# A change to a kernel

A Trainium2 kernel in raw Bass. Each change is traced through the code before it is run; then its result is given, and at the end why.

## The inputs

From the reference program:

~~~python
kernel_name = 'mk_dlrm_tower_d1_rec_r8_3a6094'
~~~

The reference program's inputs, by name, type and shape:

~~~text
r_dense_features: float32 [512, 128]
ids: int32 [512, 26]
tbl_0: float32 [1000, 128]
tbl_1: float32 [125000, 128]
tbl_2: float32 [12500, 128]
tbl_3: float32 [12500, 128]
tbl_4: float32 [1000, 128]
tbl_5: float32 [12500, 128]
tbl_6: float32 [1250, 128]
tbl_7: float32 [1000, 128]
tbl_8: float32 [1000, 128]
tbl_9: float32 [1250, 128]
tbl_10: float32 [1000, 128]
tbl_11: float32 [1250, 128]
tbl_12: float32 [1250, 128]
tbl_13: float32 [12500, 128]
tbl_14: float32 [12500, 128]
tbl_15: float32 [12500, 128]
tbl_16: float32 [1000, 128]
tbl_17: float32 [1250, 128]
tbl_18: float32 [1000, 128]
tbl_19: float32 [1000, 128]
tbl_20: float32 [1250, 128]
tbl_21: float32 [1250, 128]
tbl_22: float32 [1000, 128]
tbl_23: float32 [1250, 128]
tbl_24: float32 [1000, 128]
tbl_25: float32 [1000, 128]
W_top1: float32 [607, 512]
b_top1: float32 [512]
W_top2: float32 [512, 256]
b_top2: float32 [256]
W_top3: float32 [256, 1]
~~~

## The kernel

This version passes the check below.

~~~python
import concourse.bass as bass
from concourse import mybir
from contextlib import ExitStack
B, F, D = 512, 26, 128
P = 128
TILES = B // P
H1, H2 = 512, 256
VOCAB = 1000
MATCHED = [0, 4, 7, 8, 16, 18, 19, 22, 24]
GATHERED = [f for f in range(F) if f not in MATCHED]
NM, NG = len(MATCHED), len(GATHERED)
NV = F + 1
SLOT_VECTORS = [0] + [1 + f for f in MATCHED] + [1 + f for f in GATHERED]
G0 = 1 + NM
SLOTS = 32
ROWS = 8
TP = VOCAB // ROWS
MASKS = 8
CA = 13
NA1, NA2 = NV - 1, NV - 1 - CA
PAIRS1 = CA * NA1
PAIRS = PAIRS1 + (NV - 1 - CA) * NA2
KC = 4
KP = -(-PAIRS // KC)
GJ = 8
GROUPS = [list(range(NG))[i:i + 4] for i in range(0, NG, 4)]
C_BATCHES = [(0, 8), (8, 13), (13, 21), (21, 26)]
def pair_rows():
    out = []
    for c in range(NV - 1):
        for a in range(c + 1, NV):
            n = c * NA1 + a - 1 if c < CA else PAIRS1 + (c - CA) * NA2 + a - CA - 1
            u, v = sorted((SLOT_VECTORS[c], SLOT_VECTORS[a]))
            row = D + v - 1 if u == 0 else D + F + (u - 1) * F - u * (u - 1) // 2 + v - u - 1
            out.append((n // KP, n % KP, row))
    return out
def program(nc, dense, ids, ids_row, tables, w1p, w1, b1, w2, b2, w3, out):
    fp32, f32r, i32 = mybir.dt.float32, mybir.dt.float32r, mybir.dt.int32
    ALU, ACT = mybir.AluOpType, mybir.ActivationFunctionType
    ctx = ExitStack()
    with ctx:
        def sb(name, shape, dt=fp32):
            return ctx.enter_context(nc.sbuf_tensor(name, shape, dt))
        def ps(name, shape):
            return ctx.enter_context(nc.psum_tensor(name, shape, fp32))
        def sem(name):
            return ctx.enter_context(nc.semaphore(name))
        ident = sb("ident", [P, P])
        row_no = sb("row_no", [TP, ROWS])
        idx = sb("idx", [P, TILES, F], i32)
        idsb = sb("idsb", [TP, NM, B], i32)
        raw = sb("raw", [TP, 2, ROWS * D])
        hi = [sb(f"hi{i}", [TP, ROWS * D], f32r) for i in range(2)]
        lo = [sb(f"lo{i}", [TP, ROWS * D], f32r) for i in range(2)]
        mask = [sb(f"mask{i}", [TP, B], f32r) for i in range(MASKS)]
        rows = sb("rows", [P, TILES, NG, D])
        dense_sb = sb("dense_sb", [P, TILES, D])
        embT = sb("embT", [P, B, SLOTS])
        denseT = sb("denseT", [P, TILES, 4, P // 4])
        gram = sb("gram", [P, NV - 1, P // 4])
        pairs = sb("pairs", [P, KC * KP])
        pairsT = sb("pairsT", [KP, KC, P])
        w1_sb = sb("w1_sb", [P, KC, H1])
        w1a = sb("w1a", [P, H1])
        w1b = sb("w1b", [P, H1])
        w1d = sb("w1d", [P, H1])
        w2_sb = sb("w2_sb", [P, H1 // P, H2])
        w3_sb = sb("w3_sb", [P, H2 // P])
        b1_sb = sb("b1_sb", [P, H1 // P])
        b2_sb = sb("b2_sb", [P, H2 // P])
        h1 = sb("h1", [P, H1 // P, P])
        h2 = sb("h2", [P, H2 // P, P])
        y = sb("y", [1, B])
        bank = ps("bank", [P, 2, 512])
        wide = ps("wide", [P, 2, GJ, P])
        h1_ps = ps("h1_ps", [P, H1 // P, P])
        h2_ps = ps("h2_ps", [P, 4, P])
        ids_in = sem("ids_in")
        idsb_in = [sem(f"idsb_in{m}") for m in range(NM)]
        raw_in = [sem("raw_in0"), sem("raw_in1")]
        dense_in = sem("dense_in")
        w1_in = sem("w1_in")
        w_in = sem("w_in")
        rows_in = [[sem(f"rows_in{t}_{g}") for g in range(len(GROUPS))] for t in range(TILES)]
        ident_zero = sem("ident_zero")
        ident_ready = sem("ident_ready")
        row_no_ready = sem("row_no_ready")
        spare_ready = sem("spare_ready")
        w1d_ready = sem("w1d_ready")
        hi_ready = sem("hi_ready")
        lo_ready = sem("lo_ready")
        mask_ready = sem("mask_ready")
        mask_used = sem("mask_used")
        bank_full = sem("bank_full")
        bank_moved = [sem("bank_moved0"), sem("bank_moved1")]
        wide_full = sem("wide_full")
        wide_moved = [sem("wide_moved0"), sem("wide_moved1")]
        h1_full = sem("h1_full")
        h1_moved = sem("h1_moved")
        h2_full = sem("h2_full")
        h2_moved = sem("h2_moved")
        y_full = sem("y_full")
        y_moved = sem("y_moved")
        out_done = sem("out_done")
        steps = [("dense", 0, 0)] + [("match", m, 0) for m in range(NM)]
        back = [[("turn", 0)], [("turn", 1)], [("turn", 2), ("turn", 3)], [("pairsT", 0), ("layer1", 0)],
                [("layer2", 0), ("layer3", 0)]]
        for t in range(TILES):
            for g in range(len(GROUPS)):
                steps.append(("fields", t, g))
                if t:
                    steps += [(kind, t - 1, k) for kind, k in back[g]] if g < len(back) else []
            if t:
                for part in back[len(GROUPS):]:
                    steps += [(kind, t - 1, k) for kind, k in part]
            steps += [("gram", t, k) for k in range(P // 4 // GJ)]
        for part in back:
            steps += [(kind, TILES - 1, k) for kind, k in part]
        BANK = ("dense", "match", "fields", "pairsT")
        WIDE = ("gram", "turn")
        bank_steps = [s for s in steps if s[0] in BANK]
        wide_steps = [s for s in steps if s[0] in WIDE]
        def bank_no(step):
            return bank_steps.index(step)
        def wide_no(step):
            return wide_steps.index(step)
        def wait_bank_moved(eng, n):
            eng.wait_ge(bank_moved[n % 2], n // 2 + 1)
        def wait_wide_moved(eng, n):
            eng.wait_ge(wide_moved[n % 2], 2 * (n // 2 + 1))
        def wait_bank_full(eng, step):
            if step[0] == "match":
                eng.wait_ge(mask_used, ROWS * (step[1] + 1))
            else:
                eng.wait_ge(bank_full, [s for s in bank_steps if s[0] != "match"].index(step) + 1)
        def fields_move(t, g):
            group = GROUPS[g]
            n = bank_no(("fields", t, g)) % 2
            dst = embT[:, t * P:(t + 1) * P, G0 + group[0]:G0 + group[0] + len(group)].rearrange("p b f -> p f b")
            return dst, bank[:, n, 0:len(group) * P].rearrange("p (f b) -> p f b", b=P)
        def gram_moves(t, k):
            n = wide_no(("gram", t, k)) % 2
            out = []
            for s in range(4):
                q = slice(SLOTS * s, SLOTS * (s + 1))
                src = wide[q, n, :, 0:4 * (NV - 1)].rearrange("p j (s c) -> p c j s", s=4)[:, :, :, s]
                out.append((gram[q, :, k * GJ:(k + 1) * GJ], src))
            return out
        def turn_moves(t, k):
            n = wide_no(("turn", t, k)) % 2
            c0, c1 = C_BATCHES[k]
            a0, na, at = (1, NA1, c0 * NA1) if c0 < CA else (CA + 1, NA2, PAIRS1 + (c0 - CA) * NA2)
            out = []
            for s in range(4):
                dst = pairs[32 * s:32 * (s + 1), at:at + (c1 - c0) * na].rearrange("p (c a) -> p c a", a=na)
                out.append((dst, wide[0:32, n, 0:c1 - c0, SLOTS * s + a0:SLOTS * s + NV]))
            return out
        block = ctx.enter_context(nc.Block())
        @block.sync
        def _(sp):
            sp.dma_start(idx[:, :, :], ids.rearrange("(t p) f -> p t f", p=P)).then_inc(ids_in, 16)
            for m, f in enumerate(MATCHED):
                if m >= 2:
                    sp.wait_ge(hi_ready, m - 1)
                    sp.wait_ge(lo_ready, m - 1)
                table = tables[f].rearrange("(p r) d -> p (r d)", r=ROWS)
                full = TP // 16 * 16
                sp.dma_start(raw[0:full, m % 2, :], table[0:full, :]).then_inc(raw_in[m % 2], 16)
                sp.dma_start(raw[full:TP, m % 2, :], table[full:TP, :]).then_inc(raw_in[m % 2], 16)
                if m == 0:
                    sp.dma_start(dense_sb[:, :, :], dense.rearrange("(t p) d -> p t d", p=P)).then_inc(dense_in, 16)
            sp.dma_start(w1_sb[:, :, :], w1p.rearrange("p (k n) -> p k n", k=KC)).then_inc(w_in, 16)
            sp.dma_start(w1a[:, :], w1[0:D, :]).then_inc(w1_in, 16)
            sp.dma_start(w1b[:, :], w1[D + F + F * (F - 1) // 2:, :]).then_inc(w1_in, 16)
            sp.dma_start(w2_sb[:, :, :], w2.rearrange("(k p) n -> p k n", p=P)).then_inc(w_in, 16)
            with nc.allow_non_contiguous_dma(reason="small vectors laid on partitions"):
                sp.dma_start(w3_sb[:, :], w3.rearrange("(k p) o -> p (k o)", p=P)).then_inc(w_in, 16)
                sp.dma_start(b1_sb[:, :], b1.rearrange("(k p) -> p k", p=P)).then_inc(w_in, 16)
                sp.dma_start(b2_sb[:, :], b2.rearrange("(k p) -> p k", p=P)).then_inc(w_in, 16)
            sp.wait_ge(y_moved, TILES)
            sp.dma_start(out.rearrange("b o -> o b"), y[:, :]).then_inc(out_done, 16)
            sp.wait_ge(out_done, 16)
        @block.gpsimd
        def _(pool):
            nc.gpsimd.iota(row_no[:, :], pattern=[[1, ROWS]], base=0, channel_multiplier=ROWS,
                           allow_small_or_imprecise_dtypes=True).then_inc(row_no_ready, 1)
            nc.gpsimd.memset(ident[:, :], 0.0).then_inc(ident_zero, 1)
            pool.wait_ge(ident_zero, 1)
            nc.gpsimd.affine_select(out=ident[:, :], in_=ident[:, :], compare_op=ALU.not_equal, fill=1.0, base=0,
                                    pattern=[[-1, P]], channel_multiplier=1).then_inc(ident_ready, 1)
            pool.wait_ge(ids_in, 16)
            for t in range(TILES):
                for g, group in enumerate(GROUPS):
                    for n in group:
                        f = GATHERED[n]
                        pool.indirect_dma_start(
                            out=rows[:, t, n, :], out_offset=None, in_=tables[f],
                            in_offset=bass.IndirectOffsetOnAxis(ap=idx[:, t, f:f + 1], axis=0),
                        ).then_inc(rows_in[t][g], 16)
        @block.scalar
        def _(act):
            for m, f in enumerate(MATCHED):
                act.dma_start(idsb[:, m, :], ids_row[m:m + 1, :].to_broadcast([TP, B])).then_inc(idsb_in[m], 16)
            def split(m):
                act.wait_ge(raw_in[m % 2], 32 * (m // 2 + 1))
                if m >= 2:
                    act.wait_ge(mask_used, ROWS * (m - 1))
                nc.scalar.activation(hi[m % 2][:, :], raw[:, m % 2, :], ACT.Copy).then_inc(hi_ready, 1)
            def move_bank(step, dst, src):
                n = bank_no(step)
                wait_bank_full(act, step)
                nc.scalar.activation(dst, src, ACT.Copy).then_inc(bank_moved[n % 2], 1)
            def move_wide(step, pieces, share=1):
                n = wide_no(step)
                act.wait_ge(wide_full, n + 1)
                for dst, src in pieces:
                    last = nc.scalar.activation(dst, src, ACT.Copy)
                last.then_inc(wide_moved[n % 2], share)
            split(0)
            for kind, t, k in steps:
                step = (kind, t, k)
                if kind == "dense":
                    src = bank[:, bank_no(step) % 2, :]
                    wait_bank_full(act, step)
                    nc.scalar.activation(denseT[:, :, :, :], src.rearrange("p (t j s) -> p t s j", s=4, t=TILES),
                                         ACT.Copy)
                    move_bank(step, embT[:, :, 0], src)
                elif kind == "match":
                    if t + 1 < NM:
                        split(t + 1)
                    move_bank(step, embT[:, :, 1 + t], bank[:, bank_no(step) % 2, :])
                elif kind == "fields" and bank_no(step) % 2 == 0:
                    dst, src = fields_move(t, k)
                    move_bank(step, dst, src)
                elif kind == "gram":
                    move_wide(step, gram_moves(t, k)[0:2])
                elif kind == "turn" and k % 2 == 0:
                    move_wide(step, turn_moves(t, k), 2)
                elif kind == "layer1":
                    act.wait_ge(h1_full, t + 1)
                    if t == 0:
                        act.wait_ge(w_in, 16 * 5)
                    for o in range(H1 // P):
                        last = nc.scalar.activation(h1[:, o, :], h1_ps[:, o, :], ACT.Relu, bias=b1_sb[:, o:o + 1])
                    last.then_inc(h1_moved, 1)
        @block.vector
        def _(dve):
            def masks(m):
                dve.wait_ge(idsb_in[m], 16)
                for r in range(ROWS):
                    n = m * ROWS + r
                    if n >= MASKS:
                        dve.wait_ge(mask_used, n - MASKS + 1)
                    nc.vector.tensor_scalar(mask[n % MASKS][:, :], idsb[:, m, :], row_no[:, r:r + 1], None,
                                            ALU.is_equal).then_inc(mask_ready, 1)
            def split(m):
                dve.wait_ge(hi_ready, m + 1)
                if m >= 2:
                    dve.wait_ge(mask_used, ROWS * (m - 1))
                nc.vector.tensor_tensor(lo[m % 2][:, :], raw[:, m % 2, :], hi[m % 2][:, :].bitcast(fp32),
                                        ALU.subtract).then_inc(lo_ready, 1)
            def move_bank(step, dst, src):
                n = bank_no(step)
                wait_bank_full(dve, step)
                nc.vector.tensor_copy(dst, src).then_inc(bank_moved[n % 2], 1)
            def move_wide(step, pieces, share=1):
                n = wide_no(step)
                dve.wait_ge(wide_full, n + 1)
                for dst, src in pieces:
                    last = nc.vector.tensor_copy(dst, src)
                last.then_inc(wide_moved[n % 2], share)
            nc.vector.memset(embT[:, :, NV:SLOTS], 0.0).then_inc(spare_ready, 1)
            if KC * KP > PAIRS:
                nc.vector.memset(pairs[:, PAIRS:KC * KP], 0.0).then_inc(spare_ready, 1)
            dve.wait_ge(row_no_ready, 1)
            for kind, t, k in steps:
                step = (kind, t, k)
                if kind == "match":
                    split(t)
                    masks(t)
                elif kind == "fields":
                    if t == 0 and k == 0:
                        dve.wait_ge(w1_in, 32)
                        nc.vector.tensor_tensor(w1d[:, :], w1a[:, :], w1b[:, :], ALU.add).then_inc(w1d_ready, 1)
                    if bank_no(step) % 2 == 1:
                        dst, src = fields_move(t, k)
                        move_bank(step, dst, src)
                elif kind == "gram":
                    move_wide(step, gram_moves(t, k)[2:4])
                elif kind == "turn" and k % 2 == 1:
                    move_wide(step, turn_moves(t, k), 2)
                elif kind == "pairsT":
                    move_bank(step, pairsT[:, :, :],
                              bank[0:KP, bank_no(step) % 2, :].rearrange("p (k b) -> p k b", b=P))
                elif kind == "layer2":
                    dve.wait_ge(h2_full, t + 1)
                    if t == 0:
                        dve.wait_ge(w_in, 16 * 5)
                    for o in range(H2 // P):
                        last = nc.vector.tensor_scalar(h2[:, o, :], h2_ps[:, o, :], b2_sb[:, o:o + 1], 0.0, ALU.add,
                                                       ALU.max)
                    last.then_inc(h2_moved, 1)
                elif kind == "layer3":
                    dve.wait_ge(y_full, t + 1)
                    nc.vector.tensor_copy(y[:, t * P:(t + 1) * P].rearrange("o (j s) -> o s j", s=4),
                                          h2_ps[0:1, 2, :].rearrange("o (s j) -> o s j", s=4)).then_inc(y_moved, 1)
        @block.tensor
        def _(pe):
            def bank_turn(step):
                n = bank_no(step)
                if n >= 2:
                    wait_bank_moved(pe, n - 2)
                return n % 2
            def wide_turn(step):
                n = wide_no(step)
                if n >= 2:
                    wait_wide_moved(pe, n - 2)
                return n % 2
            for kind, t, k in steps:
                step = (kind, t, k)
                if kind == "dense":
                    pe.wait_ge(ident_ready, 1)
                    pe.wait_ge(dense_in, 16)
                    n = bank_turn(step)
                    for i in range(TILES):
                        last = nc.tensor.transpose(bank[:, n, i * P:(i + 1) * P], dense_sb[:, i, :], ident[:, :])
                    last.then_inc(bank_full, 1)
                elif kind == "match":
                    n = bank_turn(step)
                    pe.wait_ge(lo_ready, t + 1)
                    for r in range(ROWS):
                        pe.wait_ge(mask_ready, t * ROWS + r + 1)
                        m = mask[(t * ROWS + r) % MASKS][:, :]
                        nc.tensor.matmul(bank[:, n, :], hi[t % 2][:, r * D:(r + 1) * D], m,
                                         start=(r == 0), stop=False)
                        last = nc.tensor.matmul(bank[:, n, :], lo[t % 2][:, r * D:(r + 1) * D], m,
                                                start=False, stop=(r == ROWS - 1))
                        last.then_inc(mask_used, 1)
                elif kind == "fields":
                    pe.wait_ge(rows_in[t][k], 16 * len(GROUPS[k]))
                    n = bank_turn(step)
                    for i, g in enumerate(GROUPS[k]):
                        last = nc.tensor.transpose(bank[:, n, i * P:(i + 1) * P], rows[:, t, g, :], ident[:, :])
                    last.then_inc(bank_full, 1)
                elif kind == "gram":
                    if k == 0:
                        u = bank_no(("fields", t, len(GROUPS) - 1))
                        wait_bank_moved(pe, u)
                        wait_bank_moved(pe, u - 1)
                        if t == 0:
                            pe.wait_ge(spare_ready, 1)
                    n = wide_turn(step)
                    for j in range(GJ):
                        b = t * P + 4 * (k * GJ + j)
                        last = nc.tensor.matmul(wide[:, n, j, 0:4 * (NV - 1)],
                                                embT[:, b:b + 4, :].rearrange("p s a -> p (s a)"),
                                                embT[:, b:b + 4, 0:NV - 1], start=True, stop=True)
                    last.then_inc(wide_full, 1)
                elif kind == "turn":
                    if k == 0:
                        u = wide_no(("gram", t, P // 4 // GJ - 1))
                        wait_wide_moved(pe, u)
                        wait_wide_moved(pe, u - 1)
                    n = wide_turn(step)
                    c0, c1 = C_BATCHES[k]
                    for c in range(c0, c1):
                        last = nc.tensor.transpose(wide[0:32, n, c - c0, :], gram[:, c, :], ident[:, :])
                    last.then_inc(wide_full, 1)
                elif kind == "pairsT":
                    u = wide_no(("turn", t, len(C_BATCHES) - 1))
                    wait_wide_moved(pe, u)
                    wait_wide_moved(pe, u - 1)
                    if t == 0:
                        pe.wait_ge(spare_ready, 2)
                    n = bank_turn(step)
                    for i in range(KC):
                        last = nc.tensor.transpose(bank[0:KP, n, i * P:(i + 1) * P], pairs[:, i * KP:(i + 1) * KP],
                                                   ident[:, :])
                    last.then_inc(bank_full, 1)
                elif kind == "layer1":
                    wait_bank_moved(pe, bank_no(("pairsT", t, 0)))
                    if t == 0:
                        pe.wait_ge(w_in, 16 * 5)
                        pe.wait_ge(w1d_ready, 1)
                    else:
                        pe.wait_ge(h1_moved, t)
                    x = denseT[:, t, :, :].rearrange("p s j -> p (s j)")
                    for o in range(H1 // P):
                        cols = slice(o * P, (o + 1) * P)
                        nc.tensor.matmul(h1_ps[:, o, :], w1d[:, cols], x, start=True, stop=False)
                        for i in range(KC):
                            last = nc.tensor.matmul(h1_ps[:, o, :], w1_sb[0:KP, i, cols], pairsT[:, i, :],
                                                    start=False, stop=(i == KC - 1))
                    last.then_inc(h1_full, 1)
                elif kind == "layer2":
                    pe.wait_ge(h1_moved, t + 1)
                    if t:
                        pe.wait_ge(y_moved, t)
                    for o in range(H2 // P):
                        for i in range(H1 // P):
                            last = nc.tensor.matmul(h2_ps[:, o, :], w2_sb[:, i, o * P:(o + 1) * P], h1[:, i, :],
                                                    start=(i == 0), stop=(i == H1 // P - 1))
                    last.then_inc(h2_full, 1)
                elif kind == "layer3":
                    pe.wait_ge(h2_moved, t + 1)
                    for i in range(H2 // P):
                        last = nc.tensor.matmul(h2_ps[0:1, 2, :], w3_sb[:, i:i + 1], h2[:, i, :],
                                                start=(i == 0), stop=(i == H2 // P - 1))
                    last.then_inc(y_full, 1)
def kernel(**inputs):
    import numpy as np
    import concourse.bacc as bacc
    from concourse import mybir
    from concourse.bass_utils import run_bass_kernel_spmd as run
    nc = bacc.Bacc("TRN2", target_bir_lowering=False, num_devices=1)
    data = {name: np.ascontiguousarray(a) for name, a in inputs.items()}
    data["ids_row"] = np.ascontiguousarray(data["ids"].T[MATCHED])
    w1p = np.zeros((P, KC, H1), data["W_top1"].dtype)
    chunk, part, row = (list(x) for x in zip(*pair_rows()))
    w1p[part, chunk] = data["W_top1"][row]
    data["w1p"] = w1p.reshape(P, KC * H1)
    arrays, h = {}, {}
    for name, a in data.items():
        arrays[name + "_in"] = a
        h[name] = nc.dram_tensor(name + "_in", a.shape, mybir.dt.from_np(a.dtype), kind="ExternalInput").ap()
    out = nc.dram_tensor("y_out", (B, 1), mybir.dt.float32, kind="ExternalOutput").ap()
    program(nc, h["r_dense_features"], h["ids"], h["ids_row"], [h[f"tbl_{f}"] for f in range(F)], h["w1p"],
            h["W_top1"], h["b_top1"], h["W_top2"], h["b_top2"], h["W_top3"], out)
    r = run(nc, [arrays], core_ids=[0])
    return r.results[0]["y_out"]
~~~

## The check

Each version is built for the chip and then run in the instruction-level simulator with its race detector on. The run must end, and the outputs must be finite and agree with the reference within bounds. A version can fail by a data race, a semaphore race, a deadlock, NaN or inf, wrong values, a read of memory that it has not written, or a refusal by the build. The simulator fills memory that was never written with NaN and refuses most reads of bytes that still belong to an earlier tile.

## Change 1, to the kernel above

~~~diff
--- before.py
+++ after.py
@@ -6,7 +6,7 @@
 TILES = B // P
 H1, H2 = 512, 256
 VOCAB = 1000
-MATCHED = [0, 4, 7, 8, 16, 18, 19, 22, 24]
+MATCHED = [0, 4, 7, 8, 16, 18, 19]
 GATHERED = [f for f in range(F) if f not in MATCHED]
 NM, NG = len(MATCHED), len(GATHERED)
 NV = F + 1
@@ -16,25 +16,28 @@
 ROWS = 8
 TP = VOCAB // ROWS
 MASKS = 8
-CA = 13
-NA1, NA2 = NV - 1, NV - 1 - CA
-PAIRS1 = CA * NA1
-PAIRS = PAIRS1 + (NV - 1 - CA) * NA2
-KC = 4
-KP = -(-PAIRS // KC)
-GJ = 8
+HALF = NV // 2
+MERGED = HALF + 1
+KC = -(-MERGED // 4)
+KX = [len(range(x, MERGED, 4)) for x in range(4)]
+KROWS = [SLOTS * min(4, MERGED - 4 * g) for g in range(KC)]
 GROUPS = [list(range(NG))[i:i + 4] for i in range(0, NG, 4)]
-C_BATCHES = [(0, 8), (8, 13), (13, 21), (21, 26)]
+NJ = P // 4
+BATCHES = [[(j, j + 16) for j in range(0, NJ, 16)]] * (TILES - 1) + [[(j, j + 8) for j in range(0, NJ, 8)]]
+def serves_itself(k, a):
+    return 1 <= a - k <= HALF
 def pair_rows():
     out = []
-    for c in range(NV - 1):
-        for a in range(c + 1, NV):
-            n = c * NA1 + a - 1 if c < CA else PAIRS1 + (c - CA) * NA2 + a - CA - 1
-            u, v = sorted((SLOT_VECTORS[c], SLOT_VECTORS[a]))
-            row = D + v - 1 if u == 0 else D + F + (u - 1) * F - u * (u - 1) // 2 + v - u - 1
-            out.append((n // KP, n % KP, row))
+    for k in range(MERGED):
+        for a in range(NV):
+            c = k if serves_itself(k, a) else k + HALF + 1
+            if c < NV and c != a:
+                u, v = sorted((SLOT_VECTORS[c], SLOT_VECTORS[a]))
+                row = D + v - 1 if u == 0 else D + F + (u - 1) * F - u * (u - 1) // 2 + v - u - 1
+                out.append((k // 4, SLOTS * (k % 4) + a, row))
+    assert len({row for _, _, row in out}) == len(out) == NV * (NV - 1) // 2
     return out
-def program(nc, dense, ids, ids_row, tables, w1p, w1, b1, w2, b2, w3, out):
+def program(nc, dense, ids, ids_row, tables, w1p, w1, own_rows, b1, w2, b2, w3, out):
     fp32, f32r, i32 = mybir.dt.float32, mybir.dt.float32r, mybir.dt.int32
     ALU, ACT = mybir.AluOpType, mybir.ActivationFunctionType
     ctx = ExitStack()
@@ -48,7 +51,7 @@
         ident = sb("ident", [P, P])
         row_no = sb("row_no", [TP, ROWS])
         idx = sb("idx", [P, TILES, F], i32)
-        idsb = sb("idsb", [TP, NM, B], i32)
+        idsb = sb("idsb", [P, NM, B], i32)
         raw = sb("raw", [TP, 2, ROWS * D])
         hi = [sb(f"hi{i}", [TP, ROWS * D], f32r) for i in range(2)]
         lo = [sb(f"lo{i}", [TP, ROWS * D], f32r) for i in range(2)]
@@ -57,9 +60,8 @@
         dense_sb = sb("dense_sb", [P, TILES, D])
         embT = sb("embT", [P, B, SLOTS])
         denseT = sb("denseT", [P, TILES, 4, P // 4])
-        gram = sb("gram", [P, NV - 1, P // 4])
-        pairs = sb("pairs", [P, KC * KP])
-        pairsT = sb("pairsT", [KP, KC, P])
+        own = sb("own", [P, KC], i32)
+        pairsT = [sb(f"pairsT{i}", [P, KC, 4, NJ]) for i in range(2)]
         w1_sb = sb("w1_sb", [P, KC, H1])
         w1a = sb("w1a", [P, H1])
         w1b = sb("w1b", [P, H1])
@@ -72,11 +74,10 @@
         h2 = sb("h2", [P, H2 // P, P])
         y = sb("y", [1, B])
         bank = ps("bank", [P, 2, 512])
-        wide = ps("wide", [P, 2, GJ, P])
-        h1_ps = ps("h1_ps", [P, H1 // P, P])
-        h2_ps = ps("h2_ps", [P, 4, P])
+        wide = ps("wide", [P, 16, P])
+        acc = [ps(f"acc{i}", [P, 4, P]) for i in range(2)]
         ids_in = sem("ids_in")
-        idsb_in = [sem(f"idsb_in{m}") for m in range(NM)]
+        idsb_in = [sem("idsb_in0"), sem("idsb_in1")]
         raw_in = [sem("raw_in0"), sem("raw_in1")]
         dense_in = sem("dense_in")
         w1_in = sem("w1_in")
@@ -94,40 +95,40 @@
         bank_full = sem("bank_full")
         bank_moved = [sem("bank_moved0"), sem("bank_moved1")]
         wide_full = sem("wide_full")
-        wide_moved = [sem("wide_moved0"), sem("wide_moved1")]
+        base_copied = sem("base_copied")
+        wide_moved = sem("wide_moved")
         h1_full = sem("h1_full")
-        h1_moved = sem("h1_moved")
+        h1_moved = [sem("h1_moved0"), sem("h1_moved1")]
         h2_full = sem("h2_full")
-        h2_moved = sem("h2_moved")
+        h2_moved = [sem("h2_moved0"), sem("h2_moved1")]
         y_full = sem("y_full")
         y_moved = sem("y_moved")
         out_done = sem("out_done")
         steps = [("dense", 0, 0)] + [("match", m, 0) for m in range(NM)]
-        back = [[("turn", 0)], [("turn", 1)], [("turn", 2), ("turn", 3)], [("pairsT", 0), ("layer1", 0)],
-                [("layer2", 0), ("layer3", 0)]]
+        LG, LT = len(GROUPS), TILES - 1
+        between = {}
+        for t in range(1, LT):
+            between["gram", t, 0] = [("layer1", t - 1, 0)]
+            between["gram", t, 1] = [("layer2", t - 1, 0)]
+            between["fields", t + 1, 0] = [("layer3", t - 1, 0)]
+        between["gram", 0, 0] = [("fields", 1, g) for g in range(3)]
+        between["fields", LT, 0].append(("layer1", LT - 1, 0))
+        between["fields", LT, 1] = [("layer2", LT - 1, 0)]
+        between["fields", LT, 2] = [("layer3", LT - 1, 0)]
         for t in range(TILES):
-            for g in range(len(GROUPS)):
-                steps.append(("fields", t, g))
-                if t:
-                    steps += [(kind, t - 1, k) for kind, k in back[g]] if g < len(back) else []
-            if t:
-                for part in back[len(GROUPS):]:
-                    steps += [(kind, t - 1, k) for kind, k in part]
-            steps += [("gram", t, k) for k in range(P // 4 // GJ)]
-        for part in back:
-            steps += [(kind, TILES - 1, k) for kind, k in part]
-        BANK = ("dense", "match", "fields", "pairsT")
-        WIDE = ("gram", "turn")
+            for step in [("fields", t, g) for g in range(LG)] + [("gram", t, n) for n in range(len(BATCHES[t]))]:
+                steps += [] if step in steps else [step]
+                steps += between.get(step, [])
+        steps += [("layer1", LT, 0), ("layer2", LT, 0), ("layer3", LT, 0)]
+        BANK = ("dense", "match", "fields")
         bank_steps = [s for s in steps if s[0] in BANK]
-        wide_steps = [s for s in steps if s[0] in WIDE]
+        wide_steps = [s for s in steps if s[0] == "gram"]
         def bank_no(step):
             return bank_steps.index(step)
         def wide_no(step):
             return wide_steps.index(step)
         def wait_bank_moved(eng, n):
             eng.wait_ge(bank_moved[n % 2], n // 2 + 1)
-        def wait_wide_moved(eng, n):
-            eng.wait_ge(wide_moved[n % 2], 2 * (n // 2 + 1))
         def wait_bank_full(eng, step):
             if step[0] == "match":
                 eng.wait_ge(mask_used, ROWS * (step[1] + 1))
@@ -138,23 +139,13 @@
             n = bank_no(("fields", t, g)) % 2
             dst = embT[:, t * P:(t + 1) * P, G0 + group[0]:G0 + group[0] + len(group)].rearrange("p b f -> p f b")
             return dst, bank[:, n, 0:len(group) * P].rearrange("p (f b) -> p f b", b=P)
-        def gram_moves(t, k):
-            n = wide_no(("gram", t, k)) % 2
-            out = []
-            for s in range(4):
-                q = slice(SLOTS * s, SLOTS * (s + 1))
-                src = wide[q, n, :, 0:4 * (NV - 1)].rearrange("p j (s c) -> p c j s", s=4)[:, :, :, s]
-                out.append((gram[q, :, k * GJ:(k + 1) * GJ], src))
-            return out
-        def turn_moves(t, k):
-            n = wide_no(("turn", t, k)) % 2
-            c0, c1 = C_BATCHES[k]
-            a0, na, at = (1, NA1, c0 * NA1) if c0 < CA else (CA + 1, NA2, PAIRS1 + (c0 - CA) * NA2)
-            out = []
-            for s in range(4):
-                dst = pairs[32 * s:32 * (s + 1), at:at + (c1 - c0) * na].rearrange("p (c a) -> p c a", a=na)
-                out.append((dst, wide[0:32, n, 0:c1 - c0, SLOTS * s + a0:SLOTS * s + NV]))
-            return out
+        def merged(t, n, s, x, first):
+            j0, j1 = BATCHES[t][n]
+            at = j0 % 16
+            dst = pairsT[t % 2][SLOTS * x:SLOTS * (x + 1), 0:KX[x], s, j0:j1]
+            c = NV * s + first + x
+            src = wide[SLOTS * s:SLOTS * (s + 1), at:at + j1 - j0, c:c + 4 * KX[x] - 3:4].rearrange("p j g -> p g j")
+            return dst, src
         block = ctx.enter_context(nc.Block())
         @block.sync
         def _(sp):
@@ -174,6 +165,7 @@
             sp.dma_start(w1b[:, :], w1[D + F + F * (F - 1) // 2:, :]).then_inc(w1_in, 16)
             sp.dma_start(w2_sb[:, :, :], w2.rearrange("(k p) n -> p k n", p=P)).then_inc(w_in, 16)
             with nc.allow_non_contiguous_dma(reason="small vectors laid on partitions"):
+                sp.dma_start(own[:, :], own_rows).then_inc(w_in, 16)
                 sp.dma_start(w3_sb[:, :], w3.rearrange("(k p) o -> p (k o)", p=P)).then_inc(w_in, 16)
                 sp.dma_start(b1_sb[:, :], b1.rearrange("(k p) -> p k", p=P)).then_inc(w_in, 16)
                 sp.dma_start(b2_sb[:, :], b2.rearrange("(k p) -> p k", p=P)).then_inc(w_in, 16)
@@ -199,8 +191,9 @@
                         ).then_inc(rows_in[t][g], 16)
         @block.scalar
         def _(act):
-            for m, f in enumerate(MATCHED):
-                act.dma_start(idsb[:, m, :], ids_row[m:m + 1, :].to_broadcast([TP, B])).then_inc(idsb_in[m], 16)
+            act.dma_start(idsb[:, 0, :], ids_row[0:1, :].to_broadcast([P, B])).then_inc(idsb_in[0], 16)
+            act.dma_start(idsb[:, 1:NM, :], ids_row[1:NM, :].rearrange("(o m) b -> o (m b)", o=1)
+                          .to_broadcast([P, (NM - 1) * B])).then_inc(idsb_in[1], 16)
             def split(m):
                 act.wait_ge(raw_in[m % 2], 32 * (m // 2 + 1))
                 if m >= 2:
@@ -210,12 +203,6 @@
                 n = bank_no(step)
                 wait_bank_full(act, step)
                 nc.scalar.activation(dst, src, ACT.Copy).then_inc(bank_moved[n % 2], 1)
-            def move_wide(step, pieces, share=1):
-                n = wide_no(step)
-                act.wait_ge(wide_full, n + 1)
-                for dst, src in pieces:
-                    last = nc.scalar.activation(dst, src, ACT.Copy)
-                last.then_inc(wide_moved[n % 2], share)
             split(0)
             for kind, t, k in steps:
                 step = (kind, t, k)
@@ -233,25 +220,32 @@
                     dst, src = fields_move(t, k)
                     move_bank(step, dst, src)
                 elif kind == "gram":
-                    move_wide(step, gram_moves(t, k)[0:2])
-                elif kind == "turn" and k % 2 == 0:
-                    move_wide(step, turn_moves(t, k), 2)
+                    act.wait_ge(wide_full, wide_no(step) + 1)
+                    for s in range(4):
+                        for x in range(4):
+                            dst, src = merged(t, k, s, x, HALF + 1)
+                            last = nc.scalar.activation(dst, src, ACT.Copy)
+                        last.then_inc(base_copied, 1)
                 elif kind == "layer1":
-                    act.wait_ge(h1_full, t + 1)
+                    act.wait_ge(h1_full, 2 * t + 1)
                     if t == 0:
-                        act.wait_ge(w_in, 16 * 5)
-                    for o in range(H1 // P):
-                        last = nc.scalar.activation(h1[:, o, :], h1_ps[:, o, :], ACT.Relu, bias=b1_sb[:, o:o + 1])
-                    last.then_inc(h1_moved, 1)
+                        act.wait_ge(w_in, 16 * 6)
+                    for o in range(2):
+                        last = nc.scalar.activation(h1[:, o, :], acc[0][:, o, :], ACT.Relu, bias=b1_sb[:, o:o + 1])
+                    last.then_inc(h1_moved[0], 1)
+                elif kind == "layer2":
+                    act.wait_ge(h2_full, 2 * t + 1)
+                    nc.scalar.activation(h2[:, 0, :], acc[0][:, 2, :], ACT.Relu,
+                                         bias=b2_sb[:, 0:1]).then_inc(h2_moved[0], 1)
         @block.vector
         def _(dve):
             def masks(m):
-                dve.wait_ge(idsb_in[m], 16)
+                dve.wait_ge(idsb_in[min(m, 1)], 16)
                 for r in range(ROWS):
                     n = m * ROWS + r
                     if n >= MASKS:
                         dve.wait_ge(mask_used, n - MASKS + 1)
-                    nc.vector.tensor_scalar(mask[n % MASKS][:, :], idsb[:, m, :], row_no[:, r:r + 1], None,
+                    nc.vector.tensor_scalar(mask[n % MASKS][:, :], idsb[0:TP, m, :], row_no[:, r:r + 1], None,
                                             ALU.is_equal).then_inc(mask_ready, 1)
             def split(m):
                 dve.wait_ge(hi_ready, m + 1)
@@ -263,15 +257,8 @@
                 n = bank_no(step)
                 wait_bank_full(dve, step)
                 nc.vector.tensor_copy(dst, src).then_inc(bank_moved[n % 2], 1)
-            def move_wide(step, pieces, share=1):
-                n = wide_no(step)
-                dve.wait_ge(wide_full, n + 1)
-                for dst, src in pieces:
-                    last = nc.vector.tensor_copy(dst, src)
-                last.then_inc(wide_moved[n % 2], share)
             nc.vector.memset(embT[:, :, NV:SLOTS], 0.0).then_inc(spare_ready, 1)
-            if KC * KP > PAIRS:
-                nc.vector.memset(pairs[:, PAIRS:KC * KP], 0.0).then_inc(spare_ready, 1)
+            nc.vector.memset(wide[:, :, 4 * NV:4 * NV + 1], 0.0).then_inc(spare_ready, 1)
             dve.wait_ge(row_no_ready, 1)
             for kind, t, k in steps:
                 step = (kind, t, k)
@@ -286,35 +273,35 @@
                         dst, src = fields_move(t, k)
                         move_bank(step, dst, src)
                 elif kind == "gram":
-                    move_wide(step, gram_moves(t, k)[2:4])
-                elif kind == "turn" and k % 2 == 1:
-                    move_wide(step, turn_moves(t, k), 2)
-                elif kind == "pairsT":
-                    move_bank(step, pairsT[:, :, :],
-                              bank[0:KP, bank_no(step) % 2, :].rearrange("p (k b) -> p k b", b=P))
+                    if wide_no(step) == 0:
+                        dve.wait_ge(w_in, 16 * 6)
+                    for s in range(4):
+                        dve.wait_ge(base_copied, 4 * wide_no(step) + s + 1)
+                        for x in range(4):
+                            dst, src = merged(t, k, s, x, 0)
+                            part = own[SLOTS * x:SLOTS * (x + 1), 0:KX[x]]
+                            last = nc.vector.copy_predicated(dst, part[:, :, None].to_broadcast(dst.shape), src)
+                    last.then_inc(wide_moved, 1)
+                elif kind == "layer1":
+                    dve.wait_ge(h1_full, 2 * t + 2)
+                    for o in range(2):
+                        last = nc.vector.tensor_scalar(h1[:, 2 + o, :], acc[1][:, o, :], b1_sb[:, 2 + o:3 + o], 0.0,
+                                                       ALU.add, ALU.max)
+                    last.then_inc(h1_moved[1], 1)
                 elif kind == "layer2":
-                    dve.wait_ge(h2_full, t + 1)
-                    if t == 0:
-                        dve.wait_ge(w_in, 16 * 5)
-                    for o in range(H2 // P):
-                        last = nc.vector.tensor_scalar(h2[:, o, :], h2_ps[:, o, :], b2_sb[:, o:o + 1], 0.0, ALU.add,
-                                                       ALU.max)
-                    last.then_inc(h2_moved, 1)
+                    dve.wait_ge(h2_full, 2 * t + 2)
+                    nc.vector.tensor_scalar(h2[:, 1, :], acc[1][:, 2, :], b2_sb[:, 1:2], 0.0, ALU.add,
+                                            ALU.max).then_inc(h2_moved[1], 1)
                 elif kind == "layer3":
                     dve.wait_ge(y_full, t + 1)
                     nc.vector.tensor_copy(y[:, t * P:(t + 1) * P].rearrange("o (j s) -> o s j", s=4),
-                                          h2_ps[0:1, 2, :].rearrange("o (s j) -> o s j", s=4)).then_inc(y_moved, 1)
+                                          acc[0][0:1, 3, :].rearrange("o (s j) -> o s j", s=4)).then_inc(y_moved, 1)
         @block.tensor
         def _(pe):
             def bank_turn(step):
                 n = bank_no(step)
                 if n >= 2:
                     wait_bank_moved(pe, n - 2)
-                return n % 2
-            def wide_turn(step):
-                n = wide_no(step)
-                if n >= 2:
-                    wait_wide_moved(pe, n - 2)
                 return n % 2
             for kind, t, k in steps:
                 step = (kind, t, k)
@@ -347,64 +334,52 @@
                         u = bank_no(("fields", t, len(GROUPS) - 1))
                         wait_bank_moved(pe, u)
                         wait_bank_moved(pe, u - 1)
-                        if t == 0:
-                            pe.wait_ge(spare_ready, 1)
-                    n = wide_turn(step)
-                    for j in range(GJ):
-                        b = t * P + 4 * (k * GJ + j)
-                        last = nc.tensor.matmul(wide[:, n, j, 0:4 * (NV - 1)],
+                    n = wide_no(step)
+                    j0, j1 = BATCHES[t][k]
+                    before = [m for m, (_, u, v) in enumerate(wide_steps[:n])
+                              if BATCHES[u][v][0] % 16 < j0 % 16 + j1 - j0 and
+                              j0 % 16 < BATCHES[u][v][0] % 16 + BATCHES[u][v][1] - BATCHES[u][v][0]]
+                    if before:
+                        pe.wait_ge(wide_moved, before[-1] + 1)
+                    else:
+                        pe.wait_ge(spare_ready, 2)
+                    for j in range(j0, j1):
+                        b = t * P + 4 * j
+                        last = nc.tensor.matmul(wide[:, j % 16, 0:4 * NV],
                                                 embT[:, b:b + 4, :].rearrange("p s a -> p (s a)"),
-                                                embT[:, b:b + 4, 0:NV - 1], start=True, stop=True)
+                                                embT[:, b:b + 4, 0:NV], start=True, stop=True)
                     last.then_inc(wide_full, 1)
-                elif kind == "turn":
-                    if k == 0:
-                        u = wide_no(("gram", t, P // 4 // GJ - 1))
-                        wait_wide_moved(pe, u)
-                        wait_wide_moved(pe, u - 1)
-                    n = wide_turn(step)
-                    c0, c1 = C_BATCHES[k]
-                    for c in range(c0, c1):
-                        last = nc.tensor.transpose(wide[0:32, n, c - c0, :], gram[:, c, :], ident[:, :])
-                    last.then_inc(wide_full, 1)
-                elif kind == "pairsT":
-                    u = wide_no(("turn", t, len(C_BATCHES) - 1))
-                    wait_wide_moved(pe, u)
-                    wait_wide_moved(pe, u - 1)
+                elif kind == "layer1":
+                    pe.wait_ge(wide_moved, wide_no(("gram", t, len(BATCHES[t]) - 1)) + 1)
                     if t == 0:
-                        pe.wait_ge(spare_ready, 2)
-                    n = bank_turn(step)
-                    for i in range(KC):
-                        last = nc.tensor.transpose(bank[0:KP, n, i * P:(i + 1) * P], pairs[:, i * KP:(i + 1) * KP],
-                                                   ident[:, :])
-                    last.then_inc(bank_full, 1)
-                elif kind == "layer1":
-                    wait_bank_moved(pe, bank_no(("pairsT", t, 0)))
-                    if t == 0:
-                        pe.wait_ge(w_in, 16 * 5)
+                        pe.wait_ge(w_in, 16 * 6)
                         pe.wait_ge(w1d_ready, 1)
                     else:
-                        pe.wait_ge(h1_moved, t)
+                        pe.wait_ge(y_moved, t)
                     x = denseT[:, t, :, :].rearrange("p s j -> p (s j)")
                     for o in range(H1 // P):
                         cols = slice(o * P, (o + 1) * P)
-                        nc.tensor.matmul(h1_ps[:, o, :], w1d[:, cols], x, start=True, stop=False)
-                        for i in range(KC):
-                            last = nc.tensor.matmul(h1_ps[:, o, :], w1_sb[0:KP, i, cols], pairsT[:, i, :],
-                                                    start=False, stop=(i == KC - 1))
-                    last.then_inc(h1_full, 1)
+                        dst = acc[o // 2][:, o % 2, :]
+                        nc.tensor.matmul(dst, w1d[:, cols], x, start=True, stop=False)
+                        for g in range(KC):
+                            last = nc.tensor.matmul(dst, w1_sb[0:KROWS[g], g, cols],
+                                                    pairsT[t % 2][0:KROWS[g], g, :, :].rearrange("p s j -> p (s j)"),
+                                                    start=False, stop=(g == KC - 1))
+                        if o % 2:
+                            last.then_inc(h1_full, 1)
                 elif kind == "layer2":
-                    pe.wait_ge(h1_moved, t + 1)
-                    if t:
-                        pe.wait_ge(y_moved, t)
-                    for o in range(H2 // P):
-                        for i in range(H1 // P):
-                            last = nc.tensor.matmul(h2_ps[:, o, :], w2_sb[:, i, o * P:(o + 1) * P], h1[:, i, :],
-                                                    start=(i == 0), stop=(i == H1 // P - 1))
-                    last.then_inc(h2_full, 1)
+                    for o, i in [(0, 0), (0, 1), (0, 2), (0, 3), (1, 0), (1, 1), (1, 2), (1, 3)]:
+                        if o == 0 and i % 2 == 0:
+                            pe.wait_ge(h1_moved[i // 2], t + 1)
+                        last = nc.tensor.matmul(acc[o][:, 2, :], w2_sb[:, i, o * P:(o + 1) * P], h1[:, i, :],
+                                                start=(i == 0), stop=(i == H1 // P - 1))
+                        if i == H1 // P - 1:
+                            last.then_inc(h2_full, 1)
                 elif kind == "layer3":
-                    pe.wait_ge(h2_moved, t + 1)
                     for i in range(H2 // P):
-                        last = nc.tensor.matmul(h2_ps[0:1, 2, :], w3_sb[:, i:i + 1], h2[:, i, :],
+                        pe.wait_ge(h2_moved[i], t + 1)
+                    for i in range(H2 // P):
+                        last = nc.tensor.matmul(acc[0][0:1, 3, :], w3_sb[:, i:i + 1], h2[:, i, :],
                                                 start=(i == 0), stop=(i == H2 // P - 1))
                     last.then_inc(y_full, 1)
 def kernel(**inputs):
@@ -418,6 +393,8 @@
     w1p = np.zeros((P, KC, H1), data["W_top1"].dtype)
     chunk, part, row = (list(x) for x in zip(*pair_rows()))
     w1p[part, chunk] = data["W_top1"][row]
+    data["own_rows"] = np.array([[serves_itself(4 * g + p // SLOTS, p % SLOTS) for g in range(KC)]
+                                 for p in range(P)], np.int32)
     data["w1p"] = w1p.reshape(P, KC * H1)
     arrays, h = {}, {}
     for name, a in data.items():
@@ -425,6 +402,6 @@
         h[name] = nc.dram_tensor(name + "_in", a.shape, mybir.dt.from_np(a.dtype), kind="ExternalInput").ap()
     out = nc.dram_tensor("y_out", (B, 1), mybir.dt.float32, kind="ExternalOutput").ap()
     program(nc, h["r_dense_features"], h["ids"], h["ids_row"], [h[f"tbl_{f}"] for f in range(F)], h["w1p"],
-            h["W_top1"], h["b_top1"], h["W_top2"], h["b_top2"], h["W_top3"], out)
+            h["W_top1"], h["own_rows"], h["b_top1"], h["W_top2"], h["b_top2"], h["W_top3"], out)
     r = run(nc, [arrays], core_ids=[0])
     return r.results[0]["y_out"]
~~~

### Trace

1. Hunks in order.
 - `MATCHED` shrinks to 7, so `NM`=7, `NG`=19, `G0`=8, and `GROUPS` has 5 entries (4,4,4,4,3).
 - New pair layout: `HALF`=13, `MERGED`=14, `KC`=4, `KX`=[4,4,3,3], `KROWS`=[128,128,128,64].
 - `BATCHES` holds two of 16 columns for t=0..2 and four of 8 for t=3.
 - `pair_rows` and `w1p` are rebuilt, and the input `own_rows` is new.
 - `idsb` grows to 128 partitions and is loaded by two DMAs on two semaphores.
 - `gram`, `pairs`, the turns and their waits go. `own` and two `pairsT` tensors come.
 - PSUM becomes `bank`, `wide [P,16,P]` and two `acc`.
 - The step order is rebuilt through `between`.
 - ACT copies a base and DVE overwrites by `copy_predicated`. Layers 1 and 2 are split over ACT and DVE.
 - `w_in` now counts six DMAs.

2. Space. `wide` is 16*512 = 8192 B, or 4 banks; `bank` takes 2 and the `acc` tensors 1 each, which gives 8 of 8. In SBUF, `rows` grows by 4096 B and `idsb` shrinks by 4096 B. `gram` (3328 B) and `pairs` leave, and about 2 KiB of `pairsT` is added. The total falls.

3. Do the pairs cover all 351? Own entries have k in 0..13 and a in k+1..k+13: 14*13 = 182. Other entries have c=k+14 for k in 0..12, with 27-13-1 = 13 values of a each: 169. The sum is 351. Own pairs have low index ≤13 and difference ≤13. The others have difference ≥14, or both indices ≥14. They are disjoint, so the assert holds.

4. Does the device layout match? `merged` puts k=4g+x at partition 32x+a, chunk g. `pair_rows` gives `(k // 4, SLOTS * (k % 4) + a)`, and `own_rows` uses `4 * g + p // SLOTS, p % SLOTS`. All agree. Source column: 27s+first+x, step 4. The base with x=1 reads 15,19,23,27 (+27s). For s<3, column 27 is the next sample's first column, which is finite and meets zero weight because k=13 gives c=27. For s=3 it is column 108, which no matmul writes.

5. Who writes column 108? `memset(wide[:, :, 4 * NV:4 * NV + 1], 0.0)` covers all 16 slots. The first gram has `before` empty and takes `wait_ge(spare_ready, 2)`, both increments being DVE's in order. ACT reads after `wide_full`, so the memset is ordered before it. Matmuls clear only bits, per the Trainium skill's page on PSUM, so the zeros stay. VectorE may write PSUM in fp32.

6. Spare rows: a=27..31 come from embT slots 27..31, zeroed by the first memset, and `G0`+19 = 27 fills the rest. In chunk 3 only x=0,1 are written (64 rows), and layer1 reads `0:KROWS[3]` = 64. Chunks 0..2 have all 128 rows written. No unwritten bytes are read.

7. Sample order: `b = t * P + 4 * j`, quadrant s holds sample 4j+s, and the destination is `s, j0:j1`. `denseT` is "p t s j", and `y` is turned back by "(j s) -> s j". For the batch (16,32), `at`=0 and PE uses j % 16, which agree.

8. Step list. dense, match 0..6, fields(0,0..4), gram(0,0), fields(1,0..2), gram(0,1), fields(1,3..4), gram(1,0), layer1(0), gram(1,1), layer2(0), fields(2,0), layer3(0), and so on. For t=3: fields(3,0), layer3(1), layer1(2), fields(3,1), layer2(2), fields(3,2), layer3(2), fields(3,3..4), four grams and the three layers. `between["fields", LT, 0]` exists from t=2 before the append. The early fields are not duplicated.

9. Bank counts. dense is 0, matches 1..7, fields(0,*) 8..12, fields(1,*) 13..17. gram(0,0) has u=12: `bank_moved[0]`≥7 (indices 0,2..12) and `bank_moved[1]`≥6 (1..11). Both are reachable. The change of hand on `bank_moved[1]`, ACT at 7 to DVE at 9, is ordered because PE fills 9 only after 7 has moved. PE fills 15 only after 13 has moved by DVE; DVE must finish gram(0,0) first, which needs only ACT's base and `w_in`. No cycle.

10. Is `wide` reused safely? The indices are 0..9. gram(1,0)=2 waits `wide_moved`≥2. gram(3,0)=6 waits 6. gram(3,1)=7 uses slots 8..15 and its last overlap is index 5, so it waits 6. Index 8 waits 7 and index 9 waits 8. Half of `wide` is exactly two banks, so PE and the readers are on different banks there.

11. Do ACT and DVE collide in PSUM? DVE reads quadrant s only after `base_copied` ≥ 4n+s+1, when ACT has left it for s+1 of the same banks. The PSUM page says different quadrants of one bank are clean. ACT's next batch is in other banks or after `wide_moved`.

12. `pairsT[t % 2]` reuse: ACT's base for t=2 overwrites what layer1(0) read. PE issues layer1(0) before gram(2,0), matmuls complete in order, and ACT waits that gram's `wide_full`. For t=3, layer1(1) sits after gram(2,0). Layer1 itself waits `wide_moved` through the last batch, for t=3 at 10. Closed.

13. `acc`. ACT reads acc[0] at `h1_full` 2t+1 while PE fills acc[1]. Layer2 writes acc[0] column 2 after `h1_moved[0]`, and acc[1] after `h1_moved[1]`, waited at i=2. Layer3 waits both `h2_moved`. Layer1(t) waits `y_moved`≥t, and layer3(t-1) always precedes it. Each accumulation group in a bank ends before the next start. h1 and h2 rewrites follow PE's later increment.

14. `w_in`: w1_sb, w2, own, w3, b1, b2 make six, and every consumer waits 96. DVE waits before its first use of `own`, which also covers its b1 and b2 reads; ACT waits at layer1(0).

15. `copy_predicated` operands: destination and mask both start at partition 32x in SBUF, and the data is the single PSUM tensor. The VectorE page's rule on two SBUF inputs in different quadrants is met, as is the one-PSUM-input rule. Shapes are [32,KX,nj] for all three. The Trainium skill does not say which dtypes a mask may have; int32 zeros and ones are the plain choice.

16. The ids DMA: destination [128,6,512], source [128,3072] broadcast. Counts match (3072 per partition) and the destination row is contiguous, but the shapes differ in rank. Whether the builder insists on equal shapes is not printed. `masks` waits `idsb_in[1]`≥16 for m≥1, one DMA per semaphore, and reads `0:TP`.

17. Weighing. No race, cycle or wrong index was found. The riskiest new access is the shared reading of `wide` by ACT and DVE, closed by `dve.wait_ge(base_copied, 4 * wide_no(step) + s + 1)`. The residual risk is a build refusal over the ids DMA's shapes or the predicated copy. The forecast is a pass.

Verdict before the run: it passes the check (chance of passing: 80 in 100).

### Result

The version passed the check.

## Why change 1 passed

A near version failed with a data race:

~~~text
PsumBankConflict: PSUM bank conflict (core 0): PE WRITE(acc1) and the earlier DVE READ(acc1) both use PSUM bank 7, partitions 0-31, and nothing orders them: the earlier instruction is DVE instruction #121 and engine PE is only synchronized with DVE instructions through #119.
Prior Instruction I-788 : DVE TensorScalarPtr out=[dt.float32@h1_set+384:[[512, 128], [1, 128]]] in=[dt.float32@acc1_set+128:[[512, 128], [1, 128]], dt.float32@b1_sb_set+3:[[4, 128], [1, 1]], 0] op0=AluOpType.add reverse0=False op1=AluOpType.max reverse1=False apply_transpose=False is_tensor_scalar_addr=False is_scalar_tensor_tensor=False is_tensor_tensor_scan=False negate_second_output=False  update:S[h1_moved1]++1
[cut]
~~~

From that version to this one:

~~~diff
--- before.py
+++ after.py
@@ -369,12 +369,11 @@
                             last.then_inc(h1_full, 1)
                 elif kind == "layer2":
-                    for half in range(2):
-                        pe.wait_ge(h1_moved[half], t + 1)
-                        for o in range(H2 // P):
-                            for i in (2 * half, 2 * half + 1):
-                                last = nc.tensor.matmul(acc[o][:, 2, :], w2_sb[:, i, o * P:(o + 1) * P], h1[:, i, :],
-                                                        start=(i == 0), stop=(i == H1 // P - 1))
-                            if half:
-                                last.then_inc(h2_full, 1)
+                    for o, i in [(0, 0), (0, 1), (0, 2), (0, 3), (1, 0), (1, 1), (1, 2), (1, 3)]:
+                        if o == 0 and i % 2 == 0:
+                            pe.wait_ge(h1_moved[i // 2], t + 1)
+                        last = nc.tensor.matmul(acc[o][:, 2, :], w2_sb[:, i, o * P:(o + 1) * P], h1[:, i, :],
+                                                start=(i == 0), stop=(i == H1 // P - 1))
+                        if i == H1 // P - 1:
+                            last.then_inc(h2_full, 1)
                 elif kind == "layer3":
                     for i in range(H2 // P):
~~~

The place where the near version broke is layer2's first write into `acc[1]`. DVE reads `acc[1][:, o, :]` for `h1[:, 2 + o, :]` and raises `h1_moved[1]` only after its second read. ACT's half of h1 comes from `acc[0]` and raises `h1_moved[0]`.

In this version the pairs run (0,0) to (0,3) first, all into `acc[0]`. `pe.wait_ge(h1_moved[i // 2], t + 1)` is met for `h1_moved[1]` at (0,2), so both DVE reads are complete before (1,0) writes `acc[1][:, 2, :]`.

The near version looped by `half`. After `pe.wait_ge(h1_moved[half], t + 1)` with half 0, it wrote both `acc[0]` and `acc[1]`, with no wait on DVE's half. The message names that pair: a PE write to acc1 against DVE #121, the read at `acc1_set+128` that updates `h1_moved1`, with PE synchronized only through #119. The columns differ (2 against 1), but bank 7 and partitions 0-31 are the same.

The deciding rule, from the PSUM page and repeated by the message, is that PSUM is guarded by bank and quadrant, not by address. The page says that such a collision on trn2 raises an error and can spoil data. The near version on a chip: not run.

The trace in hindsight. The forecast was right. Step 13 decided it: "acc[1] after h1_moved[1], waited at i=2" is exactly what the near version lacked. Step 17 ranked the shared reading of `wide` as riskiest, whereas the near failure lay in `acc[1]`; its closing line for `wide` still holds.

The recounts agree: 182 + 169 = 351 pairs, 8 PSUM banks, six `w_in` DMAs for 96, `wide_moved` reaching 10.

Steps 15 and 16 left builder behaviour open. The pass settles that the build and simulator accept the int32 mask of `copy_predicated` and the ids DMA whose two sides differ in rank; it settles nothing about the chip.

To carry over. When a layer's PSUM output is split over two banks drained by different engines, check that the next layer's first write into each bank waits for that bank's own reader, even when the columns differ.
